# A change to a kernel

A Trainium2 kernel in raw Bass. Each change is traced through the code before it is run; then its result is given, and at the end why.

## The inputs

From the reference program:

~~~python
kernel_name = 'mk_conv_attn_hybrid_d2_conv_nhwc128_r4_65f8a1'
~~~

The reference program's inputs, by name, type and shape:

~~~text
x: float32 [8, 16, 16, 32]
L0_conv_w_in: float32 [32, 32]
L0_conv_b_in: float32 [32]
L0_conv_dw_w: float32 [3, 3, 1, 32]
L0_conv_dw_b: float32 [32]
L0_conv_ln_g: float32 [32]
L0_conv_ln_b: float32 [32]
L0_conv_w_off: float32 [32, 144]
L0_conv_b_off: float32 [144]
L0_conv_w_msk: float32 [32, 72]
L0_conv_b_msk: float32 [72]
L0_conv_w_out: float32 [32, 32]
L0_conv_b_out: float32 [32]
L1_ffn_router_w: float32 [32, 8]
L1_ffn_router_b: float32 [8]
L1_ffn_expert_w: float32 [8, 32, 32]
L1_ffn_expert_b: float32 [8, 32]
~~~

## The kernel

This version passes the check below. Parts that the changes do not touch are left out, as marked.

~~~python
from contextlib import ExitStack
import concourse.bass as bass
from concourse import mybir
F32 = mybir.dt.float32
I32 = mybir.dt.int32
ALU = mybir.AluOpType
ACT = mybir.ActivationFunctionType
AX = mybir.AxisListType.X
NI, H, W, C = 8, 16, 16, 32
P = NI * H
G, GC = 8, 4
K = 3
NP = K * K
NOFF, NMSK = 2 * NP * G, NP * G
NPROJ = NOFF + NMSK
PAD = 2 * NI
D = K
TW = 2 * K - 1
CHUNKS = ((0, 4), (4, 8), (12, 4))
MAXG = 8 * G
SLOTS = 5
HALVES = 2
GA = 2
GI = NI // GA
GT = GI * HALVES
NT = NI * HALVES
NE = 8
GN_EPS, CONV_EPS, LN_EPS = 1e-5, 1e-6, 1e-5
SCORE_BOUND = float(C)
MAGIC = 1597463007.0
OUT_OF_RACE = -1e30
WARM = (6, 6, 1, 2, 2, 5, 14, 3, 0, 0, 9, 7, 0, 4, 3, 1, 5)
def bcast(ap, dim, n):
    shape = list(ap.shape)
    return ap.unsqueeze(dim).to_broadcast(shape[:dim] + [n] + shape[dim:])
def window(x0, nx):
    spans = [(s, max(0, -s - x0), min(nx, W - s - x0)) for s in range(1 - K, K)]
    return sorted(spans, key=lambda t: (t[2] - t[1] != nx, t[0]))
def hybrid_block(nc, a, out):
    with ExitStack() as ctx:
        def sb(name, shape, dt=F32):
            return ctx.enter_context(nc.sbuf_tensor(name, shape, dt))
        def sem(name):
            return ctx.enter_context(nc.semaphore(name))
# ... lines 45 to 56 left out
        wide_ident = sb("wide_ident", [P, P + 2 * PAD])
        ident = wide_ident[:, PAD:PAD + P]
        same_image = sb("same_image", [P, NI])
        seg_mean = sb("seg_mean", [P, P])
# ... lines 61 to 80 left out
        proj_w = sb("proj_w", [97, 3, NPROJ])
        expert_b_bd = sb("expert_b_bd", [GT * NE, GT, C])
        x_sum = sb("x_sum", [P, C])
        x_cent = sb("x_cent", [P, W * C])
# ... lines 85 to 139 left out
        att_r = sb("att_r", [P, NT])
        tok2 = sb("tok2", [P, NT, C])
        tok2_ln = sb("tok2_ln", [P, NT, C])
        ln2T = sb("ln2T", [P, GA, HALVES, P])
        lsame = sb("lsame", [P, NT, NE])
        first = sb("first", [P, NT, NE])
        second = sb("second", [P, NT, NE])
        l_rest = sb("l_rest", [P, NT, NE])
        top = sb("top", [P, 6, NT])
        gate = sb("gate", [P, NT, NE])
        gateT = sb("gateT", [GT * NE, GA, P])
        gated = image_flat[:, NI * HALVES * HALVES * P:].rearrange(
            "p (a n h e c) -> p a n h e c", a=GA, n=GI, h=HALVES, e=NE)
# ... lines 153 to 155 left out
        ps = ctx.enter_context(nc.psum_tensor("ps", [P, 8, 512], F32))
        image_dram = nc.dram_tensor("image_dram", [P, W * C], F32).ap()
# ... lines 158 to 164 left out
        (vec_T, x_mean, x_var, xT_done, conv_done, x_proj_done, conv_T, proj_done, images_done, flag_sum,
         taps_used, sampT_done, conv_out, lnT_done, scores_done, pv_done, att_done, ln2T_done, logits_done,
         gateT_done, experts_done, residual_done) = (
            sem(n) for n in ("vec_T", "x_mean", "x_var", "xT_done", "conv_done", "x_proj_done", "conv_T",
                             "proj_done", "images_done", "flag_sum", "taps_used", "sampT_done", "conv_out",
                             "lnT_done", "scores_done", "pv_done", "att_done", "ln2T_done", "logits_done", "gateT_done",
                             "experts_done", "residual_done"))
        (x_squared, gn_std_ready, conv_squared, conv_std_ready, x_proj_ready, gT_ready, probs_ready, abs_ready,
         hats_ready, over_ready, sampT_ready, tok_squared, tok_std_ready, lnT_ready, exp_done, attT_ready, ln2T_ready,
         tok2_squared, tok2_std_ready, gap_exp, gateT_ready, residual_kept) = (
            sem(n) for n in ("x_squared", "gn_std_ready", "conv_squared", "conv_std_ready", "x_proj_ready",
                             "gT_ready", "probs_ready", "abs_ready", "hats_ready", "over_ready", "sampT_ready",
                             "tok_squared", "tok_std_ready", "lnT_ready", "exp_done", "attT_ready", "ln2T_ready",
                             "tok2_squared", "tok2_std_ready", "gap_exp", "gateT_ready", "residual_kept"))
        (seg_ready, conv_w_ready, x_summed, x_centred, x_sqsummed, x_normed, xnT_ready, conv_summed, conv_normed,
         logits_read, over_added, flag_ready, taps_ready, samp_ready, tok_centred, tok_summed, tok_normed,
# ... lines 181 to 187 left out
        def pbank(b, n=512, at=0):
            return ps[:, b, at:at + n]
        proj_ps = ps[:, :, :].rearrange("p b (t j) -> p (b t) j", t=2)
        CHUNK_SLOT = (12, 4, 0)
        IMG0 = 3
        ACC = (2, 0, 1)
        CONV_OUT = PV = 3
        SCORE = (5, 6)
        EXPERT = (7, 0, 5, 6)
        ROW_OF = (0, 1, 2, 5, 8)
        ORDER = ((4, 3, 2, 1, 0), (0, 1, 4, 2, 3), (4, 0, 1, 2, 3))
        IMAGE_ORDER = (3, 4, 2, 1, 0)
        def part(buf, ch, per, pattern, **sizes):
            x0, nx = CHUNKS[ch]
            return buf[:, per * x0 * G:per * (x0 + nx) * G].rearrange(pattern, **sizes)
        def hat_of(ch):
            return part(hat, ch, 2 * NP * D, "p (s d j) -> p s d j", s=2 * NP, d=D)
        def weight_views(ch):
            n = CHUNKS[ch][1] * G
            return (my[:, ch % 2, 0:D * NP * n].rearrange("p (d s j) -> p d s j", d=D, s=NP),
                    coef[:, ch % 2, 0:D * K * TW * n].rearrange("p (r t j) -> p r t j", r=D * K, t=TW),
                    side1[:, ch % 2, 0:D * K * D * n].rearrange("p (r t j) -> p r t j", r=D * K, t=D),
                    side2[:, ch % 2, 0:D * K * n].rearrange("p (r j) -> p r j", r=D * K))
        def y_weights(engine, ch):
            return engine.tensor_tensor(weight_views(ch)[0], bcast(part(prob, ch, NP, "p (s j) -> p s j", s=NP), 1, D),
                                        hat_of(ch)[:, NP:2 * NP, :, :].rearrange("p s d j -> p d s j"), ALU.mult)
        def x_weights(engine, ch, dy):
            weight, rows, s1, s2 = weight_views(ch)
            hats = hat_of(ch)
            def pair(kx, d0, d1):
                return (bcast(weight[:, dy, kx * K:(kx + 1) * K, :], 2, d1 - d0),
                        hats[:, kx * K:(kx + 1) * K, d0:d1, :])
            r = slice(dy * K, (dy + 1) * K)
            engine.tensor_tensor(rows[:, r, 0:3, :], *pair(0, 0, 3), ALU.mult)
            engine.tensor_tensor(s1[:, r, :, :], *pair(1, 0, 3), ALU.mult)
            engine.tensor_tensor(rows[:, r, 3:5, :], *pair(2, 1, 3), ALU.mult)
            return engine.tensor_tensor(s2[:, r, :].unsqueeze(2), *pair(2, 0, 1), ALU.mult)
        def tokens_of(t, ga, h, q2):
            return t.rearrange("n y (b q) c -> q (y b) n c", q=4)[2 * h + q2, :, ga * GI:(ga + 1) * GI, :]
        def store(engine, ga, h):
            for q2 in range(2):
                engine.dma_start(tokens_of(out, ga, h, q2),
                                 result[64 * q2:64 * q2 + 64, ga * GT + h * GI:ga * GT + (h + 1) * GI, :]
                                 ).then_inc(stored, 16)
# ... lines 232 to 272 left out
        def _(g):
            count = [0]
            def then(ins):
                count[0] += 1
                ins.then_inc(pool_step, 1)
                g.wait_ge(pool_step, count[0])
            def where(view, pattern, base, mult, op, fill):
                return g.affine_select(out=view, in_=view, compare_op=op, fill=fill, base=base,
                                       pattern=pattern, channel_multiplier=mult)
# ... lines 282 to 320 left out
            then(where(tile_mask[:, :], [[NE, GT]], NE - 1, -1, ALU.is_ge, 0.0))
            g.tensor_tensor(expert_b_bd[:, :, :], bcast(expert_b8[:, :], 1, GT),
                            bcast(tile_mask[:, :], 2, C), ALU.mult).then_inc(late_ready, 1)
            g.iota(priority[:, :], [[-1, NE]], base=NE, channel_multiplier=0,
                   allow_small_or_imprecise_dtypes=True)
            for x0, nx in CHUNKS:
                g.iota(coord_x[:, NP * x0:NP * (x0 + nx)].rearrange("p (i j x) -> p i j x", i=K, j=K),
                       [[1, K], [0, K], [1, nx]], base=x0 - 1, channel_multiplier=0,
                       allow_small_or_imprecise_dtypes=True)
            g.iota(coord_ky[:, :], [[0, K], [1, K]], base=-1, channel_multiplier=0,
                   allow_small_or_imprecise_dtypes=True)
            g.iota(part_no[:, :], [[0, 1]], base=0, channel_multiplier=1)
            g.iota(pixel_no[:, :], [[1, W]], base=0, channel_multiplier=0,
                   allow_small_or_imprecise_dtypes=True).then_inc(late_ready, 1)
            for ch in range(1, len(CHUNKS)):
                g.wait_ge(hats_ready, ch + 1)
                g.wait_ge(taps_ready, (ch - 1) * TW + 1)
                y_weights(g, ch).then_inc(y_weights_ready, 1)
            g.wait_ge(y_weights_ready, len(CHUNKS) - 1)
            for dy in range(D):
                ins = x_weights(g, len(CHUNKS) - 1, dy)
            ins.then_inc(x_weights_ready, 1)
            for pair in range(GA * GI // 2 - 1):
                ga, q = pair // 2, pair % 2 * 2
                g.wait_ge(gated_ready, 2 * pair + 2)
                x = gated[:, ga, q:q + 2, :, :, :].rearrange("p q h e c -> p (q h) (e c)")
                for n in (NE * C // 2, NE * C // 4):
                    then(g.tensor_tensor(x[:, :, 0:n], x[:, :, 0:n], x[:, :, n:2 * n], ALU.add))
                g.tensor_tensor(moe[:, ga, q:q + 2, :, :].rearrange("p q h c -> p (q h) c"), x[:, :, 0:C], x[:, :, C:2 * C],
                                ALU.add).then_inc(pair_summed, 1)
                if pair == 1:
                    g.wait_ge(pair_summed, 2)
                    g.wait_ge(residual_kept, 1)
                    res = result[:, 0:GT, :].rearrange("p (h q) c -> p h q c", h=HALVES)
                    g.tensor_tensor(res, res, moe[:, 0, :, :, :].rearrange("p q h c -> p h q c"), ALU.add
                                    ).then_inc(result_ready, 1)
        @block.tensor
        def _(pe):
            def keep_warm(bank, n):
                for _ in range(n):
                    pe.matmul(pbank(bank, P), ident, ident, start=True, stop=True)
            pe.wait_ge(consts, 1)
            keep_warm(7, WARM[0])
            pe.wait_ge(seg_ready, 1)
            pe.wait_ge(x_summed, 1)
            pe.matmul(pbank(0, C), seg_mean[:, :], x_sum[:, :], start=True, stop=True).then_inc(x_mean, 1)
            keep_warm(7, WARM[1])
            pe.wait_ge(x_sqsummed, 1)
            pe.matmul(pbank(0, C), seg_mean[:, :], x_sqsum[:, :], start=True, stop=True).then_inc(x_var, 1)
            keep_warm(7, WARM[2])
            pe.wait_ge(vec_in, 4 * 16)
            pe.transpose(pbank(1, 12), vec_rows[:, :, :].rearrange("r q c -> r (q c)"),
                         ident[0:12, 0:12]).then_inc(vec_T, 1)
            keep_warm(7, WARM[3])
            pe.wait_ge(x_normed, 1)
            for b in range(4):
                ins = pe.transpose(pbank(4, P, b * P), x_rows[:, b * P:(b + 1) * P], ident)
            ins.then_inc(xT_done, 1)
            keep_warm(7, WARM[11])
            pe.wait_ge(conv_w_ready, 1)
            pe.matmul(pbank(2), conv_bias[:, :], bcast(centring[:, :], 1, W), start=True, stop=False,
                      skip_group_check=True)
            pe.wait_ge(xnT_ready, 1)
            for b in range(4):
                lo, hi = (1, 6) if b == 0 else (0, 5) if b == 3 else (0, 6)
                x0 = 4 * b - 1 + lo
                for dy in range(K):
                    ins = pe.matmul(pbank(2, (hi - lo) * C, x0 * C),
                                    xnT[:, b, dy:dy + H, :], conv_w[:, dy, lo:hi, :],
                                    start=False, stop=(b == 3 and dy == K - 1), skip_group_check=True)
            ins.then_inc(conv_done, 1)
            pe.wait_ge(b_in_in, 16)
            pe.wait_ge(ones_ready, 1)
            pe.matmul(pbank(3), ones[0:1, :], bcast(b_in_row[:, :], 1, W), start=True, stop=False,
                      skip_group_check=True)
            pe.wait_ge(w_in_ready, 1)
            for b in range(4):
                ins = pe.matmul(pbank(3, P, b * P), xnT[:, b, 1:1 + H, :], w_in_bd[:, :, :],
                                start=False, stop=(b == 3), skip_group_check=True)
            ins.then_inc(x_proj_done, 1)
            keep_warm(7, WARM[4])
            pe.wait_ge(conv_normed, 1)
            for t in range(6):
                n = min(3, W - 3 * t) * C
                bank, at = (0, t * P) if t < 2 else (1, (t - 2) * P)
                ins = pe.transpose(ps[0:n, bank, at:at + P], c_norm[:, 3 * C * t:3 * C * t + n], ident)
                if t in (1, 5):
                    ins.then_inc(conv_T, 1)
            keep_warm(7, WARM[5])
            pe.wait_ge(proj_w_ready, 1)
            for ch, (x0, nx) in enumerate(CHUNKS):
                pe.wait_ge(gT_ready, 1 if ch == 0 else 3)
                if ch == 1:
                    pe.wait_ge(x_proj_ready, 1)
                for i in range(nx):
                    x = x0 + i
                    ins = pe.matmul(proj_ps[:, CHUNK_SLOT[ch] + i, 0:NPROJ], gT[:, x // 3, :],
                                    proj_w[:, x % 3, :], start=True, stop=True)
                ins.then_inc(proj_done, 1)
            for ch, tys in ((0, IMAGE_ORDER[:2]), (1, IMAGE_ORDER[2:])):
                pe.wait_ge(abs_ready, ch + 1)
                pe.wait_ge(hats_ready, ch + 1)
                for ty in tys:
                    at = PAD + NI * (ty - (K - 1))
                    pe.matmul(pbank(IMG0 + ty), wide_ident[:, at:at + P],
                              x_proj[:, :], start=True, stop=True).then_inc(images_done, 1)
            for ch, (x0, nx) in enumerate(CHUNKS):
                if ch == 1:
                    pe.wait_ge(over_added, 1)
                    pe.matmul(ps[0:1, 1, 0:1], over_all[:, :], ones[:, 0:1], start=True, stop=True).then_inc(flag_sum, 1)
                    pe.wait_ge(flag_ready, 1)
                for ty in range(TW):
                    k = ch * TW + ty
                    if ch == 1 and ty < 4:
                        keep_warm(ACC[2], WARM[12 + ty])
                    pe.wait_ge(taps_ready, k + 1)
                    view = taps[:, k % SLOTS, 0:TW * nx * C].rearrange("p (t j) -> p t j", t=TW)
                    for j, (s, lo, hi) in enumerate(window(x0, nx)):
                        ins = pe.matmul(pbank(ACC[ch], (hi - lo) * C, lo * C), ident,
                                        view[:, s + K - 1, lo * C:hi * C],
                                        start=(ty == 0 and j == 0), stop=(ty == TW - 1 and j == TW - 1),
                                        skip_group_check=True)
                    ins.then_inc(taps_used, 1)
            for b in range(4):
                pe.wait_ge(samp_ready, sum(x0 < 4 * (b + 1) for x0, _ in CHUNKS))
                ins = pe.transpose(pbank(7, P, b * P), samp[:, b * P:(b + 1) * P], ident)
            ins.then_inc(sampT_done, 1)
            pe.wait_ge(late_ready, 1)
            for ga in range(GA):
                pe.wait_ge(sampT_ready, ga + 1)
                for q2 in range(2):
                    out_ps = ps[64 * q2:64 * q2 + 64, CONV_OUT + ga, 0:GT * C].rearrange("p (h n c) -> p h n c", h=HALVES, n=GI)
                    for n in range(GI):
                        ins = pe.matmul(out_ps[:, :, n, :], sampT[:, ga * GI + n, :, :],
                                        w_out_bd[:, q2:4:2, :], start=True, stop=True)
                ins.then_inc(conv_out, 1)
            keep_warm(7, WARM[6])
            def channels_first(bank, src, ga):
                for h in range(HALVES):
                    i = ga * GT + h * GI
                    t = pe.transpose(pbank(bank, P, h * P), src[:, i:i + GI, :], ident)
                return t
            def scores(n):
                ga, q = n // GI, n % GI
                if n >= 2:
                    pe.wait_ge(exp_done, n - 1)
                for h in range(HALVES):
                    ins = pe.matmul(pbank(SCORE[n % 2], 2 * P, h * 2 * P), lnT[q * C:(q + 1) * C, ga, h, :],
                                    lnT[q * C:(q + 1) * C, ga, :, :], start=True, stop=True)
                ins.then_inc(scores_done, 1)
            def weighted(n):
                ga, q = n // GI, n % GI
                pe.wait_ge(exp_done, n + 1)
                for h in range(HALVES):
                    ins = pe.matmul(ps[q * C:(q + 1) * C, PV + ga, 0:HALVES * P], tok_ln[:, ga * GT + h * GI + q, :],
                                    probs[:, n, h, :], start=(h == 0), stop=(h == HALVES - 1))
                ins.then_inc(pv_done, 1)
            def att_to_tokens(ga):
                pe.wait_ge(attT_ready, ga + 1)
                for h in range(HALVES):
                    ins = pe.transpose(pbank(PV + ga, P, (HALVES + h) * P), attT[:, ga, h * P:(h + 1) * P], ident)
                ins.then_inc(att_done, 1)
            def router_bias():
                pe.matmul(pbank(1, GT * NE), ones[0:1, :], bcast(router_b_row[:, :], 1, GT), start=True,
                          stop=False, skip_group_check=True)
            def router(ga):
                pe.wait_ge(ln2T_ready, ga + 1)
                for h in range(HALVES):
                    ins = pe.matmul(pbank(1, GI * NE, h * GI * NE), ln2T[:, ga, h, :], router_bd[:, :, :],
                                    start=False, stop=True, skip_group_check=True)
                ins.then_inc(logits_done, 1)
            def residual(ga):
                g = slice(ga * GT, (ga + 1) * GT)
                total = pbank(PV + ga, GT * C)
                pe.wait_ge(gate_ready, ga + 1)
                pe.transpose(ps[0:GT * NE, 1, P:2 * P], gate[:, g, :], ident).then_inc(gateT_done, 1)
                pe.matmul(total, ident, tok2[:, g, :], start=True, stop=False, skip_group_check=True)
                pe.wait_ge(gateT_ready, ga + 1)
                pe.matmul(total, gateT[:, ga, :], expert_b_bd[:, :, :], start=False, stop=True,
                          skip_group_check=True).then_inc(residual_done, 1)
            def experts(ga):
                for q in range(GI):
                    if ga > 0:
                        pe.wait_ge(gated_ready, (ga - 1) * GI + q + 1)
                    for h in range(HALVES):
                        ins = pe.matmul(pbank(EXPERT[q], NE * C, h * NE * C), ln2T[q * C:(q + 1) * C, ga, h, :],
                                        expert4[q * C:(q + 1) * C, :, :], start=True, stop=True)
                    ins.then_inc(experts_done, 1)
            for ga in range(GA):
                pe.wait_ge(tok_normed, ga + 1)
                channels_first(2 - ga, tok_ln, ga).then_inc(lnT_done, 1)
            keep_warm(7, WARM[7])
            pe.wait_ge(lnT_ready, 1)
            scores(0)
            scores(1)
            for n in range(NI):
                keep_warm(7, WARM[8])
                weighted(n)
                if n + 2 < NI:
                    if n + 2 == GI:
                        pe.wait_ge(lnT_ready, 2)
                    scores(n + 2)
                if n == GI - 1:
                    att_to_tokens(0)
            keep_warm(7, WARM[9])
            att_to_tokens(1)
            keep_warm(7, WARM[10])
            pe.wait_ge(late_ready, 4)
            router_bias()
            pe.wait_ge(tok2_normed, 1)
            channels_first(2, tok2_ln, 0).then_inc(ln2T_done, 1)
            router(0)
            experts(0)
            keep_warm(2, WARM[16])
            residual(0)
            router_bias()
            pe.wait_ge(tok2_normed, 2)
            channels_first(2, tok2_ln, 1).then_inc(ln2T_done, 1)
            router(1)
            experts(1)
            residual(1)
        @block.scalar
        def _(act):
            def load_table(func, done):
                act.activation(table[:, :], ones[0:1, 0:1], func).then_inc(table_step, 1)
                act.wait_ge(table_step, done)
            act.wait_ge(ones_ready, 1)
            load_table(ACT.Sqrt, 1)
            for i, name in enumerate(("dw_b", "ln_g", "ln_b")):
                act.dma_start(vec_rows[NP + i:NP + i + 1, :, :],
                              a[name].unsqueeze(0).unsqueeze(0).to_broadcast([1, 4, C])).then_inc(vec_in, 16)
            act.wait_ge(consts, 2)
            act.wait_ge(x_centred, 1)
            act.activation(x_sq[:, :], x_cent[:, :], ACT.Square).then_inc(x_squared, 1)
            act.wait_ge(x_var, 1)
            act.activation(gn_std[:, :], pbank(0, C), ACT.Sqrt, bias=eps[:, 0:1]).then_inc(gn_std_ready, 1)
            act.wait_ge(consts, 3)
            act.wait_ge(xT_done, 1)
            act.activation(xnT[:, :, 1:1 + H, :], pbank(4).rearrange("p (b y n) -> p b y n", b=4, n=NI),
                           ACT.Copy).then_inc(xnT_ready, 1)
            act.wait_ge(conv_done, 1)
            act.activation(c_sq[:, :], pbank(2), ACT.Square).then_inc(conv_squared, 1)
            act.wait_ge(conv_summed, 1)
            act.activation(c_std[:, :], c_sum[:, :], ACT.Sqrt, bias=eps[:, 1:2], scale=1.0 / C).then_inc(conv_std_ready, 1)
            load_table(ACT.Gelu, 2)
            act.wait_ge(consts, 4)
            act.wait_ge(conv_w_ready, 1)
            for lo, hi, n in ((0, 2, 96), (2, 5, 96), (5, 6, 32)):
                act.wait_ge(conv_T, 1 if lo == 0 else 2)
                at = (lo if lo == 0 else lo - 2) * P
                act.activation(gT[0:n, lo:hi, :].rearrange("p t j -> p (t j)"),
                               ps[0:n, 0 if lo == 0 else 1, at:at + (hi - lo) * P], ACT.Gelu,
                               bias=vec_cols[0:n, 11:12], scale=vec_cols[0:n, 10:11]
                               ).then_inc(gT_ready, 1)
            act.wait_ge(x_proj_done, 1)
            act.activation(x_proj[:, :], pbank(3), ACT.Copy).then_inc(x_proj_ready, 1)
            load_table(ACT.Exp, 3)
            for ch, (x0, nx) in enumerate(CHUNKS):
                slot = CHUNK_SLOT[ch]
                off = proj_ps[:, slot:slot + nx, 0:NOFF].rearrange("p x (s g) -> p x s g", g=G)
                here = hat_of(ch)
                by_x = here.rearrange("p s d (x g) -> p d x s g", g=G)
                ab = absoff[:, 0:2 * NP * nx * G].rearrange("p (s j) -> p s j", s=2 * NP)
                act.wait_ge(logits_read, ch + 1)
                p = part(prob, ch, NP, "p (s j) -> p (s j)", s=NP)
                act.activation(p, p, ACT.Exp).then_inc(probs_ready, 1)
                if ch > 0:
                    act.wait_ge(over_ready, ch)
                act.activation(ab.rearrange("p s (x g) -> p x s g", g=G), off, ACT.Abs).then_inc(abs_ready, 1)
                act.activation(by_x[:, 0], off, ACT.Relu, scale=-1.0)
                act.activation(by_x[:, 2], off, ACT.Relu)
                act.wait_ge(abs_ready, ch + 1)
                act.activation(here[:, :, 1, :], ab, ACT.Copy, bias=1.0, scale=-1.0).then_inc(hats_ready, 1)
                act.activation(over[:, 0:2 * NP * nx * G], absoff[:, 0:2 * NP * nx * G], ACT.Relu,
                               bias=minus_one[:, :], accum_out=over_sum[:, ch:ch + 1]).then_inc(over_ready, 1)
            load_table(ACT.Sqrt, 4)
            act.wait_ge(sampT_done, 1)
            for ga in range(GA):
                act.activation(sampT[:, ga * GI:(ga + 1) * GI, :, :].rearrange("p n y b -> p b y n"),
                               pbank(7).rearrange("p (b y n) -> p b y n", b=4, n=NI)[:, :, :, ga * GI:(ga + 1) * GI],
                               ACT.Copy).then_inc(sampT_ready, 1)
            def squares(ga, centred, squared):
                g = slice(ga * GT, (ga + 1) * GT)
                act.wait_ge(centred, ga + 1)
                act.activation(tok_q[:, g, :], tok_c[:, g, :], ACT.Square).then_inc(squared, 1)
            def deviation(ga, summed, times, ready):
                g = slice(ga * GT, (ga + 1) * GT)
                act.wait_ge(summed, times)
                act.activation(tok_d[:, g], tok_v[:, g], ACT.Sqrt, bias=eps[:, 0:1], scale=1.0 / C).then_inc(ready, 1)
            def exp_scores(n):
                ga, q = n // GI, n % GI
                act.wait_ge(scores_done, n + 1)
                for h in range(HALVES):
                    i = ga * GT + h * GI + q
                    ins = act.activation(probs[:, n, h, :], pbank(SCORE[n % 2], 2 * P, h * 2 * P), ACT.Exp,
                                         bias=neg_bound[:, :], accum_out=att_d[:, i:i + 1])
                ins.then_inc(exp_done, 1)
            def keep_attT(ga):
                act.wait_ge(pv_done, (ga + 1) * GI)
                act.activation(attT[:, ga, :], pbank(PV + ga, HALVES * P), ACT.Copy).then_inc(attT_ready, 1)
            def keep_lnT(dst, ga, bank, done, ready):
                act.wait_ge(done, ga + 1)
                act.activation(dst[:, ga, :, :].rearrange("p h t -> p (h t)"), pbank(bank, 2 * P), ACT.Copy).then_inc(ready, 1)
            def gates(ga):
                g = slice(ga * GT, (ga + 1) * GT)
                act.wait_ge(gap_ready, ga + 1)
                act.activation(top[:, 2, g], top[:, 1, g], ACT.Exp).then_inc(gap_exp, 1)
                act.wait_ge(gateT_done, ga + 1)
                act.activation(gateT[:, ga, :], ps[0:GT * NE, 1, P:2 * P], ACT.Copy).then_inc(gateT_ready, 1)
            squares(0, tok_centred, tok_squared)
            squares(1, tok_centred, tok_squared)
            deviation(0, tok_summed, 1, tok_std_ready)
            deviation(1, tok_summed, 2, tok_std_ready)
            load_table(ACT.Exp, 5)
            keep_lnT(lnT, 0, 2, lnT_done, lnT_ready)
            exp_scores(0)
            keep_lnT(lnT, 1, 1, lnT_done, lnT_ready)
            for n in range(1, GI):
                exp_scores(n)
            keep_attT(0)
            exp_scores(GI)
            exp_scores(GI + 1)
            squares(0, tok2_centred, tok2_squared)
            exp_scores(GI + 2)
            exp_scores(GI + 3)
            keep_attT(1)
            load_table(ACT.Sqrt, 6)
            keep_lnT(ln2T, 0, 2, ln2T_done, ln2T_ready)
            squares(1, tok2_centred, tok2_squared)
            deviation(1, tok2_summed, 1, tok2_std_ready)
            load_table(ACT.Exp, 7)
            gates(0)
            act.wait_ge(residual_done, 1)
            act.activation(result[:, 0:GT, :].rearrange("p t c -> p (t c)"), pbank(PV, GT * C), ACT.Copy
                           ).then_inc(residual_kept, 1)
            keep_lnT(ln2T, 1, 2, ln2T_done, ln2T_ready)
            gates(1)
            act.wait_ge(result_ready, 2)
            store(act, 1, 1)
        @block.vector
        def _(v):
            count = [0]
            def then(ins):
                count[0] += 1
                ins.then_inc(step, 1)
                v.wait_ge(step, count[0])
            v.wait_ge(consts, 1)
            then(v.tensor_reduce(same_image[:, :], ident.rearrange("p (y n) -> p n y", n=NI), AX, ALU.add))
            v.tensor_scalar(seg_mean[:, :].rearrange("p (y n) -> p y n", n=NI), bcast(same_image[:, :], 1, H),
                            1.0 / (H * W), None, ALU.mult).then_inc(seg_ready, 1)
            then(v.tensor_reduce(centring[:, :], ident.rearrange("p (q c) -> p c q", c=C), AX, ALU.add))
            v.tensor_scalar(centring[:, :], centring[:, :], -1.0 / C, None, ALU.add)
            v.wait_ge(x_in, 16)
            v.tensor_reduce(x_sum[:, :], x_rows[:, :].rearrange("p (x c) -> p c x", c=C), AX,
                            ALU.add).then_inc(x_summed, 1)
            v.wait_ge(x_mean, 1)
            xr = x_rows[:, :].rearrange("p (x c) -> p x c", c=C)
            xc = x_cent[:, :].rearrange("p (x c) -> p x c", c=C)
            v.tensor_tensor(xc, xr, bcast(pbank(0, C), 1, W), ALU.subtract).then_inc(x_centred, 1)
            v.wait_ge(x_squared, 1)
            v.tensor_reduce(x_sqsum[:, :], x_sq[:, :].rearrange("p (x c) -> p c x", c=C), AX,
                            ALU.add).then_inc(x_sqsummed, 1)
            v.wait_ge(gn_std_ready, 1)
            then(v.reciprocal(gn_rstd[:, :], gn_std[:, :]))
            v.tensor_tensor(xr, xc, bcast(gn_rstd[:, :], 1, W), ALU.mult).then_inc(x_normed, 1)
            v.wait_ge(vec_T, 1)
            v.tensor_copy(vec_cols[:, NP:12], pbank(1, 3, NP))
            for dx in range(K):
                ins = v.tensor_copy(vec_cols[:, (K - 1 - dx) * K:(K - dx) * K], ps[:, 1, dx:NP:K])
            then(ins)
            v.wait_ge(consts, 2)
            taps_c = vec_cols[:, 0:NP].rearrange("p (s d) -> p d s", s=K)
            v.tensor_scalar(conv_bias[:, :], ones[:, :], vec_cols[:, 9:10], 0.25, ALU.mult, ALU.mult)
            def tap_weights(xi):
                q = slice(32 * xi, 32 * xi + 32)
                return v.tensor_tensor(conv_w[q, :, xi:xi + K, :],
                                       centring[q, :].unsqueeze(1).unsqueeze(1).to_broadcast([32, K, K, C]),
                                       bcast(taps_c[q, :, :], 3, C), ALU.mult)
            tap_weights(0)
            tap_weights(1)
            tap_weights(2)
            tap_weights(3).then_inc(conv_w_ready, 1)
            v.wait_ge(conv_squared, 1)
            v.tensor_reduce(c_sum[:, :], c_sq[:, :].rearrange("p (x c) -> p x c", c=C), AX, ALU.add).then_inc(conv_summed, 1)
            v.wait_ge(conv_std_ready, 1)
            then(v.reciprocal(c_rstd[:, :], c_std[:, :]))
            v.tensor_tensor(c_norm[:, :].rearrange("p (x c) -> p x c", c=C),
                            pbank(2).rearrange("p (x c) -> p x c", c=C), bcast(c_rstd[:, :], 2, C),
                            ALU.mult).then_inc(conv_normed, 1)
            def mask_logits(ch):
                x0, nx = CHUNKS[ch]
                slot = CHUNK_SLOT[ch]
                v.wait_ge(proj_done, ch + 1)
                logits = proj_ps[:, slot:slot + nx, NOFF:NPROJ]
                lm = l_max[:, x0 * G:(x0 + nx) * G].rearrange("p (x g) -> p x g", g=G)
                then(v.tensor_reduce(lm, logits.rearrange("p x (s g) -> p x g s", g=G), AX, ALU.max))
                v.tensor_tensor(part(prob, ch, NP, "p (s x g) -> p x s g", s=NP, g=G),
                                logits.rearrange("p x (s g) -> p x s g", g=G), bcast(lm, 2, NP),
                                ALU.subtract).then_inc(logits_read, 1)
            def denominators(ch):
                x0, nx = CHUNKS[ch]
                j = slice(x0 * G, (x0 + nx) * G)
                v.wait_ge(probs_ready, ch + 1)
                then(v.tensor_reduce(den[:, j], part(prob, ch, NP, "p (s j) -> p j s", s=NP), AX, ALU.add))
                v.reciprocal(rden[:, j], den[:, j])
            def by_window_column(ch, dys=range(D)):
                _, rows, s1, s2 = weight_views(ch)
                r = slice(dys[0] * K, (dys[-1] + 1) * K)
                then(v.tensor_tensor(rows[:, r, 1:4, :], rows[:, r, 1:4, :], s1[:, r], ALU.add))
                then(v.tensor_tensor(rows[:, r, 2, :], rows[:, r, 2, :], s2[:, r], ALU.add))
            def window_row_1(ch):
                rows = weight_views(ch)[1]
                then(v.tensor_tensor(rows[:, 1], rows[:, 1], rows[:, 3], ALU.add))
            def window_rows_2_3(ch):
                rows = weight_views(ch)[1]
                then(v.tensor_tensor(rows[:, 2], rows[:, 2], rows[:, 4], ALU.add))
                then(v.tensor_tensor(rows[:, 2:6:3], rows[:, 2:6:3], rows[:, 6:8], ALU.add))
            def products(ch, tys):
                x0, nx = CHUNKS[ch]
                rows = weight_views(ch)[1]
                spans = window(x0, nx)
                whole = [s for s, lo, hi in spans if hi - lo == nx]
                for ty in tys:
                    k = ch * TW + ORDER[ch].index(ty)
                    if ch == 0:
                        v.wait_ge(images_done, IMAGE_ORDER.index(ty) + 1)
                    if k >= SLOTS:
                        v.wait_ge(taps_used, k - SLOTS + 1)
                    co = rows[:, ROW_OF[ty], :, :]
                    dst = taps[:, k % SLOTS, 0:TW * nx * C].rearrange("p (t j) -> p t j", t=TW)
                    img = pbank(IMG0 + ty)
                    at = (x0 + whole[0]) * C
                    view = img[:, at:at + nx * C]
                    src = bass.AP(view.tensor, view.offset, [view.ap[0], [C, len(whole)], [GC, nx * G], [1, GC]])
                    t0, t1 = whole[0] + K - 1, whole[-1] + K
                    ins = v.tensor_tensor(dst[:, t0:t1, :].rearrange("p t (j c) -> p t j c", c=GC),
                                          bcast(co[:, t0:t1, :], 3, GC), src, ALU.mult)
                    for s, lo, hi in spans[len(whole):]:
                        at = (x0 + lo + s) * C
                        ins = v.tensor_tensor(dst[:, s + K - 1, lo * C:hi * C].rearrange("p (j c) -> p j c", c=GC),
                                              bcast(co[:, s + K - 1, lo * G:hi * G], 2, GC),
                                              img[:, at:at + (hi - lo) * C].rearrange("p (j c) -> p j c", c=GC),
                                              ALU.mult)
                    ins.then_inc(taps_ready, 1)
            mask_logits(0)
            denominators(0)
            mask_logits(1)
            v.wait_ge(hats_ready, 1)
            then(y_weights(v, 0))
            for dy in range(D):
                ins = x_weights(v, 0, dy)
            then(ins)
            mask_logits(2)
            by_window_column(0)
            window_row_1(0)
            window_rows_2_3(0)
            products(0, ORDER[0])
            denominators(1)
            v.wait_ge(over_ready, len(CHUNKS))
            v.tensor_reduce(over_all[:, :], over_sum[:, :], AX, ALU.add).then_inc(over_added, 1)
            v.wait_ge(y_weights_ready, 1)
            then(x_weights(v, 1, 0))
            by_window_column(1, [0])
            v.wait_ge(flag_sum, 1)
            v.tensor_scalar(flag[:, :], ps[0:1, 1, 0:1], 0.0, None, ALU.is_gt).then_inc(flag_ready, 1)
            products(1, [0])
            then(x_weights(v, 1, 1))
            by_window_column(1, [1])
            window_row_1(1)
            products(1, [1])
            then(x_weights(v, 1, 2))
            by_window_column(1, [2])
            products(1, [4])
            window_rows_2_3(1)
            products(1, [2, 3])
            denominators(2)
            v.wait_ge(x_weights_ready, 1)
            by_window_column(2)
            products(2, [4, 0])
            window_row_1(2)
            window_rows_2_3(2)
            products(2, [1, 2, 3])
            v.wait_ge(flag_ready, 1)
            far = v.value_load(flag[0:1, 0:1], min_val=0, max_val=1)
            with v.If(far > 0):
                v.wait_ge(img_spread, NI * 16)
                v.wait_ge(late_ready, 4)
                v.wait_ge(taps_used, len(CHUNKS) * TW)
                v.tensor_scalar(row_no[:, :], part_no[:, :], NI.bit_length() - 1, None, ALU.logical_shift_right)
                v.drain()
                v.tensor_copy(row_f[:, :], row_no[:, :])
                v.memset(gen_acc[:, :], 0.0)
                v.drain()
                v.tensor_scalar(gen_ky[:, :], coord_ky[:, :], row_f[:, :], None, ALU.add)
                for ch in range(len(CHUNKS)):
                    hats = hat_of(ch)
                    v.tensor_tensor(part(gen_x, ch, NP, "p (s j) -> p s j", s=NP), hats[:, 0:NP, 2, :],
                                    hats[:, 0:NP, 0, :], ALU.subtract)
                    v.tensor_tensor(part(gen_y, ch, NP, "p (s j) -> p s j", s=NP), hats[:, NP:, 2, :],
                                    hats[:, NP:, 0, :], ALU.subtract)
                v.drain()
                for ch, (x0, nx) in enumerate(CHUNKS):
                    gx = part(gen_x, ch, NP, "p (s x g) -> p s x g", s=NP, g=G)
                    gy = part(gen_y, ch, NP, "p (s j) -> p s j", s=NP)
                    cx = coord_x[:, NP * x0:NP * (x0 + nx)].rearrange("p (s x) -> p s x", s=NP)
                    v.tensor_tensor(gx, gx, bcast(cx, 3, G), ALU.add)
                    v.tensor_tensor(gy, gy, bcast(gen_ky[:, :], 2, nx * G), ALU.add)
                v.drain()
                def nearness(coords, number):
                    v.tensor_scalar(gen_d[:, :], coords[:, :], number, 1.0, ALU.subtract, ALU.add)
                    v.drain()
                    v.tensor_scalar(gen_q[:, :], gen_d[:, :], -1.0, 2.0, ALU.mult, ALU.add)
                    v.drain()
                    v.tensor_tensor(gen_d[:, :], gen_d[:, :], gen_q[:, :], ALU.min)
                    v.drain()
# ... lines 836 to 864 left out
            def group(ga):
                return slice(ga * GT, (ga + 1) * GT)
            def centre(ga, src, centred):
                g = group(ga)
                then(v.tensor_reduce(tok_s[:, g], src[:, g, :], AX, ALU.add))
                v.scalar_tensor_tensor(out=tok_c[:, g, :], in0=bcast(tok_s[:, g], 2, C), scalar=-1.0 / C,
                                       in1=src[:, g, :], op0=ALU.mult, op1=ALU.add).then_inc(centred, 1)
            def sum_squares(ga, squared):
                v.wait_ge(squared, ga + 1)
                return v.tensor_reduce(tok_v[:, group(ga)], tok_q[:, group(ga), :], AX, ALU.add)
            def scale(ga, dst, normed):
                g = group(ga)
                v.tensor_tensor(dst[:, g, :], tok_c[:, g, :], bcast(tok_r[:, g], 2, C), ALU.mult).then_inc(normed, 1)
            def by_deviation(ga, dst, ready, times, normed):
                v.wait_ge(ready, times)
                then(v.reciprocal(tok_r[:, group(ga)], tok_d[:, group(ga)]))
                scale(ga, dst, normed)
            def inv_sqrt(y, src, factor, epsilon):
                var, t = nw[:, 0, :], nw[:, 1, :]
                then(v.tensor_scalar(var, src, factor, epsilon, ALU.mult, ALU.add))
                then(v.tensor_scalar(t.bitcast(I32), var.bitcast(I32), 1, None, ALU.logical_shift_right))
                then(v.tensor_scalar(y.bitcast(I32), t.bitcast(I32), -1.0, MAGIC, ALU.mult, ALU.add))
                for _ in range(3):
                    then(v.scalar_tensor_tensor(out=t, in0=y, scalar=-0.5, in1=y, op0=ALU.mult, op1=ALU.mult))
                    then(v.tensor_tensor(t, t, var, ALU.mult))
                    then(v.scalar_tensor_tensor(out=y, in0=t, scalar=1.5, in1=y, op0=ALU.add, op1=ALU.mult))
# ... lines 891 to 900 left out
            def attended(ga):
                g = group(ga)
                v.wait_ge(exp_done, (ga + 1) * GI)
                then(v.reciprocal(att_r[:, g], att_d[:, g]))
                v.wait_ge(att_done, ga + 1)
                o = pbank(PV + ga, GT * C, HALVES * P).rearrange("p (t c) -> p t c", c=C)
                then(v.tensor_tensor(tok2[:, g, :], o, bcast(att_r[:, g], 2, C), ALU.mult))
                then(v.tensor_tensor(tok2[:, g, :], tok2[:, g, :], tok[:, g, :], ALU.add))
                centre(ga, tok2, tok2_centred)
            def choose(ga):
                g = group(ga)
                gap, e, total, rtotal, mark = (top[:, i, g] for i in range(1, 6))
                marks = lsame[:, g, :]
                v.wait_ge(logits_done, ga + 1)
# ... lines 915 to 929 left out
                v.wait_ge(gap_exp, ga + 1)
                then(v.tensor_scalar(total, e, 1.0, None, ALU.add))
                v.reciprocal(rtotal, total)
                then(v.tensor_tensor(second[:, g, :], marks, bcast(mark, 2, NE), ALU.is_equal))
                then(v.tensor_tensor(second[:, g, :], second[:, g, :], bcast(e, 2, NE), ALU.mult))
                then(v.tensor_tensor(second[:, g, :], first[:, g, :], second[:, g, :], ALU.add))
                v.tensor_tensor(gate[:, g, :], second[:, g, :], bcast(rtotal, 2, NE), ALU.mult).then_inc(gate_ready, 1)
                v.wait_ge(gate_ready, ga + 1)
            def gated_experts(ga):
                by_image = gate[:, group(ga), :].rearrange("p (h q) e -> p q h e", h=HALVES)
                for q in range(GI):
                    v.wait_ge(experts_done, ga * GI + q + 1)
                    v.tensor_tensor(gated[:, ga, q, :, :, :], pbank(EXPERT[q]).rearrange("p (h e c) -> p h e c", h=HALVES, e=NE),
                                    bcast(by_image[:, q, :, :], 3, C), ALU.mult).then_inc(gated_ready, 1)
# ... lines 944 to 955 left out
            then(v.tensor_reduce(moe[:, 1, 2:4, :, :].rearrange("p q h c -> p (q h) c"),
                                 gated[:, 1, 2:4, :, :, :].rearrange("p q h e c -> p (q h) c e"), AX, ALU.add))
            v.wait_ge(residual_done, 2)
            v.wait_ge(pair_summed, 3)
            v.wait_ge(result_ready, 1)
            v.tensor_tensor(result[:, group(1), :].rearrange("p (h q) c -> p h q c", h=HALVES),
                            pbank(PV + 1, GT * C).rearrange("p (h q c) -> p h q c", h=HALVES, q=GI),
                            moe[:, 1, :, :, :].rearrange("p q h c -> p h q c"), ALU.add).then_inc(result_ready, 1)
_ARGS = {"x": "x", "L0_conv_w_in": "w_in", "L0_conv_b_in": "b_in", "L0_conv_dw_w": "dw_w",
# ... lines 965 to 968 left out
def kernel(**inputs):
    import numpy as np
    import concourse.bacc as bacc
    from concourse.bass_utils import run_bass_kernel_spmd as run
    nc = bacc.Bacc("TRN2", target_bir_lowering=False, num_devices=1)
    arrays, aps = {}, {}
    for name, short in _ARGS.items():
        arr = np.ascontiguousarray(inputs[name])
        arrays[f"in_{short}"] = arr
        aps[short] = nc.dram_tensor(f"in_{short}", arr.shape, F32, kind="ExternalInput").ap()
    out = nc.dram_tensor("out_dram", (NI, H, W, C), F32, kind="ExternalOutput").ap()
# ... lines 980 to 982 left out
~~~

## The check

Each version is built for the chip and then run in the instruction-level simulator with its race detector on. The run must end, and the outputs must be finite and agree with the reference within bounds. A version can fail by a data race, a semaphore race, a deadlock, NaN or inf, wrong values, a read of memory that it has not written, or a refusal by the build. The simulator fills memory that was never written with NaN and refuses most reads of bytes that still belong to an earlier tile. The race detector takes semaphore waits and drains, with what follows from them, as order. Queue order serves between TensorE's matmuls and transposes, except in the row-tile case below; on another engine it does not order a compute instruction's write after an earlier compute instruction's read, whatever the distance. It also counts as data races, when nothing orders them, two engines on one PSUM bank and 32-partition quadrant, reads included; two matmuls from different row tiles of one tiling mode into one bank and quadrant; and two Pool instructions in which different Q7 cores both read or both write the same 16 partitions, the cores being counted from each operand's start partition. A wait on an engine's compute instruction covers its earlier compute instructions. Most reads of SBUF or PSUM bytes last written under another tensor's name are refused, padding included.

## Change 1, to the kernel above

~~~diff
--- before.py
+++ after.py
@@ -493,11 +493,10 @@
                 g = slice(ga * GT, (ga + 1) * GT)
                 total = pbank(PV + ga, GT * C)
                 pe.wait_ge(gate_ready, ga + 1)
-                pe.transpose(ps[0:GT * NE, 1, P:2 * P], gate[:, g, :], ident).then_inc(gateT_done, 1)
-                pe.matmul(total, ident, tok2[:, g, :], start=True, stop=False, skip_group_check=True)
+                pe.transpose(ps[0:GT * NE, PV + ga, 2 * P:3 * P], gate[:, g, :], ident).then_inc(gateT_done, 1)
                 pe.wait_ge(gateT_ready, ga + 1)
-                pe.matmul(total, gateT[:, ga, :], expert_b_bd[:, :, :], start=False, stop=True,
-                          skip_group_check=True).then_inc(residual_done, 1)
+                pe.matmul(total, gateT[:, ga, :], expert_b_bd[:, :, :], start=True, stop=False)
+                pe.matmul(total, ident, tok2[:, g, :], start=False, stop=True).then_inc(residual_done, 1)
             def experts(ga):
                 for q in range(GI):
                     if ga > 0:
@@ -532,11 +531,11 @@
             router(0)
             experts(0)
             keep_warm(2, WARM[16])
-            residual(0)
-            router_bias()
             pe.wait_ge(tok2_normed, 2)
             channels_first(2, tok2_ln, 1).then_inc(ln2T_done, 1)
+            router_bias()
             router(1)
+            residual(0)
             experts(1)
             residual(1)
         @block.scalar
@@ -626,7 +625,7 @@
                 act.wait_ge(gap_ready, ga + 1)
                 act.activation(top[:, 2, g], top[:, 1, g], ACT.Exp).then_inc(gap_exp, 1)
                 act.wait_ge(gateT_done, ga + 1)
-                act.activation(gateT[:, ga, :], ps[0:GT * NE, 1, P:2 * P], ACT.Copy).then_inc(gateT_ready, 1)
+                act.activation(gateT[:, ga, :], ps[0:GT * NE, PV + ga, 2 * P:3 * P], ACT.Copy).then_inc(gateT_ready, 1)
             squares(0, tok_centred, tok_squared)
             squares(1, tok_centred, tok_squared)
             deviation(0, tok_summed, 1, tok_std_ready)
@@ -650,10 +649,10 @@
             deviation(1, tok2_summed, 1, tok2_std_ready)
             load_table(ACT.Exp, 7)
             gates(0)
+            keep_lnT(ln2T, 1, 2, ln2T_done, ln2T_ready)
             act.wait_ge(residual_done, 1)
             act.activation(result[:, 0:GT, :].rearrange("p t c -> p (t c)"), pbank(PV, GT * C), ACT.Copy
                            ).then_inc(residual_kept, 1)
-            keep_lnT(ln2T, 1, 2, ln2T_done, ln2T_ready)
             gates(1)
             act.wait_ge(result_ready, 2)
             store(act, 1, 1)
~~~

### Trace

1. The diff, hunk by hunk.
   - `residual`: the transpose target moves from bank 1, columns 128–255, to bank `PV + ga` (3 or 4), columns 256–383. The gate matmul now comes first with `start=True`, and the `tok2` matmul second with `start=False`. Semaphores: `gate_ready`, `gateT_done`, `gateT_ready`, `residual_done`.
   - PE tail: `residual(0)` moves below `router(1)`, and `router_bias()` below the second `channels_first`.
   - `gates`: reads the transpose at its new place.
   - ACT tail: `keep_lnT(ln2T, 1, ...)` moves above the `residual_done` wait, but stays after `gates(0)`.

2. New transpose place. GT = 4·2 = 8 and NE = 8, so 64 partitions are written. Columns 2P:3P are where `att_to_tokens` wrote its h = 0 output (`(HALVES + h) * P`). `attended` reads it with the DVE into `tok2` before `centre`, and `gate_ready` increments later on that DVE queue, with `then` waits after those reads. The PE waits `gate_ready`, so the overwrite is ordered after the read. The result is fp32 in a 2 KiB bank, legal for the PE.

3. Does the transpose's `has_written` effect spoil the sum? `total` is columns 0–255. The gate matmul has `start=True`, which by the Trainium skill's PSUM page clears the bank's bits on the written quadrants and overwrites its outputs. The `tok2` matmul then adds to the same columns. ACT's read of the transpose is covered by `pe.wait_ge(gateT_ready, ga + 1)`. The swap of order closes here.

4. PE tail by hand, after `experts(0)` and `keep_warm(2, WARM[16])` (5 matmuls). Bank 2 was last read by `keep_lnT(ln2T, 0, ...)`, and `router(0)` waited `ln2T_ready` ≥ 1. Then the PE waits `tok2_normed` ≥ 2, writes bank 2, and raises `ln2T_done` to 2. `router_bias()` writes bank 1, columns 0–63. Then `router(1)` begins with `pe.wait_ge(ln2T_ready, ga + 1)`, that is `ln2T_ready` ≥ 2. Only after it comes `residual(0)`.

5. Does bank 1 still hold unread group-0 logits at that `router_bias()`? Formerly `residual(0)` stood in front with `pe.wait_ge(gate_ready, 1)`, which covered `choose(0)`. Now only `tok2_normed` ≥ 2 stands before it. Whether the DVE raises that before or after its logits reads lies in the left-out lines of `choose` and of the vector tail. A race is possible but not shown.

6. Who raises `ln2T_ready` to 2? Only `keep_lnT` raises it: the `ga = 0` call gives 1, the `ga = 1` call gives 2. In ACT's new order the `ga = 1` call comes directly after `gates(0)`.

7. Can `gates(0)` end? It waits `gap_ready` ≥ 1, computes the Exp, raises `gap_exp`, and then reaches `act.wait_ge(gateT_done, ga + 1)`, that is `gateT_done` ≥ 1. The sole increment of `gateT_done` is on the transpose in `residual`. The first such transpose is in `residual(0)`, which the PE issues after `router(1)`.

8. The chain, with values:
   - PE at `router(1)`: `ln2T_ready` is 1, needs 2.
   - ACT inside `gates(0)`: `gateT_done` is 0, needs 1.
   - The PE's missing increment lies behind ACT's wait in ACT's program; ACT's lies behind the PE's wait in the PE's program.
   
   Each queue executes its waits in program order, so neither is skipped.

9. Could another engine release it? The DVE gets `gap_exp` = 1, can finish `choose(0)` and raise `gate_ready` to 1, and `gated_experts(0)` can use `experts_done` up to 4. None of these raises `ln2T_ready` or `gateT_done`. `choose(1)` waits `logits_done` ≥ 2, which `router(1)` never gives. Pool at pair 1 waits `residual_kept` ≥ 1, which ACT would raise only after `residual_done`. All of them stall too.

10. Was the old order free of this? `residual(0)` came before the second `channels_first`, so `gateT_done` reached 1 with only `gate_ready` needed. The cycle is thus made by moving `residual(0)` below `router(1)`; moving `keep_lnT` earlier on ACT, but not above `gates(0)`, does not break it.

11. Weighing. The cycle of step 8 holds on every schedule and rests on printed lines alone. The bank 1 race of step 5 depends on unseen lines; if it exists, it could be reported before the stop. The bank and flag changes of steps 2 and 3 hold. The run is forecast to stall with the PE at `router(1)` and ACT in `gates(0)`.

Verdict before the run: it deadlocks (chance of passing: 2 in 100).

### Result

The version deadlocked.

~~~text
DeadlockException: Deadlock detected!
simulate(): machine quiescent with 51 timeline(s) still parked — deadlock:
  core 0 I-104: parked on SemWait { wait: SyncWait { sync_type: semaphore, id: 189, ant_name: Some("result_ready"), wait_mode: sem_ge_imm, wait_value: Some(1), wait_reg: None }, receive_overhead_ns: 0 }
  core 0 I-1120: parked on SemWait { wait: SyncWait { sync_type: semaphore, id: 140, ant_name: Some("logits_done"), wait_mode: sem_ge_imm, wait_value: Some(2), wait_reg: None }, receive_overhead_ns: 11 }
  core 0 I-199: parked on SemWait { wait: SyncWait { sync_type: semaphore, id: 165, ant_name: Some("residual_kept"), wait_mode: sem_ge_imm, wait_value: Some(1), wait_reg: None }, receive_overhead_ns: 35 }
  core 0 I-550: parked on SemWait { wait: SyncWait { sync_type: semaphore, id: 160, ant_name: Some("ln2T_ready"), wait_mode: sem_ge_imm, wait_value: Some(2), wait_reg: None }, receive_overhead_ns: 29 }
[cut]
~~~

## Trying a fix

Steps 6 to 8 of the trace found this fault. I-550, parked on `ln2T_ready` for 2, is the PE in `router(1)`; `logits_done` 2, `residual_kept` 1 and `result_ready` 1 lie behind it. The cut list shows no `gateT_done` line.

~~~diff
--- before.py
+++ after.py
@@ -534,4 +534,5 @@
             pe.wait_ge(tok2_normed, 2)
             channels_first(2, tok2_ln, 1).then_inc(ln2T_done, 1)
+            pe.wait_ge(gate_ready, 1)
             router_bias()
             router(1)
@@ -625,4 +626,5 @@
                 act.wait_ge(gap_ready, ga + 1)
                 act.activation(top[:, 2, g], top[:, 1, g], ACT.Exp).then_inc(gap_exp, 1)
+            def keep_gateT(ga):
                 act.wait_ge(gateT_done, ga + 1)
                 act.activation(gateT[:, ga, :], ps[0:GT * NE, PV + ga, 2 * P:3 * P], ACT.Copy).then_inc(gateT_ready, 1)
@@ -651,8 +653,10 @@
             gates(0)
             keep_lnT(ln2T, 1, 2, ln2T_done, ln2T_ready)
+            keep_gateT(0)
             act.wait_ge(residual_done, 1)
             act.activation(result[:, 0:GT, :].rearrange("p t c -> p (t c)"), pbank(PV, GT * C), ACT.Copy
                            ).then_inc(residual_kept, 1)
             gates(1)
+            keep_gateT(1)
             act.wait_ge(result_ready, 2)
             store(act, 1, 1)
~~~

ACT now raises `gap_exp`, copies `ln2T` for group 1, and only then waits `gateT_done`, so `router(1)` gets its 2. The added `gate_ready` wait puts `router_bias()` after the reads of group 0's logits, the possible race of step 5. That wait needs only `gap_exp` 1, which ACT already gives. The remaining risk is a left-out DVE line that holds `tok2_normed` 2 behind `residual(0)`, which is unlikely. Chance of passing: 91 in 100.

The patched version passed the check.

The run confirms that the split of `gates` ends the deadlock and keeps the change's order; it was not run on a chip. The wait on `gate_ready` is a guard against step 5's possible race, a guess at left-out lines. It may order more than is needed: whether `router(1)` could otherwise run beside `choose(0)` depends on left-out lines. The forecast's "needs only `gap_exp` 1" is too narrow: `choose(0)` also waits `logits_done` ≥ 1, which `router(0)` gives.

## Why change 1 failed

Each engine meets its waits in program order, so two engines stall when each one's missing increment stands behind the other's wait; the rule comes from the code. Before the change, `residual(0)` preceded `router(1)`, so the transpose whose `gateT_done` increment `gates(0)` awaits stood before the PE's wait for `ln2T_ready` 2; the change put it behind that wait. A chip would hang too (not run); the Trainium skill's page on debugging hangs names unsatisfiable semaphore waits as a cause.

The trace in hindsight. The forecast of the deadlock was right. Step 8 decided it; steps 6 and 7 found the sole incrementers, and step 9 foresaw the parked waits for `logits_done` 2 and `residual_kept` 1. Step 5 left a bank 1 race open, resting on left-out lines of `choose` and the vector tail. The patched version waits for `gate_ready` there, so its pass does not show whether the race existed without that wait. Steps 2 and 3, on the transpose's new place and the swapped flags, stand in the patched version, which the detector accepted.

To carry over. When a block that raises a semaphore is moved later on one engine, list the waits for it on the other engines and check that no increment needed by the block's new predecessors lies behind them, directly or through a further engine, including waits inside a helper that bundles two stages.
